# A change to a kernel

A Trainium2 kernel in raw Bass. Each change is traced through the code before it is run; then its result is given, and at the end why.

## The inputs

The reference program's inputs, by name, type and shape:

~~~text
x: float32 [16, 128, 256]
ctx_2048: float32 [16, 128, 256]
g_xattn: float32 [2]
g_ffn: float32 [2]
L0_xattn_time_decay: float32 [256]
L0_xattn_time_first: float32 [256]
L0_ffn_W_q: float32 [256, 128]
L0_ffn_keys: float32 [2, 64, 64]
L0_ffn_down_embed: float32 [512, 256]
L0_ffn_up_embed: float32 [512, 256]
L0_ffn_gate_w: float32 [256, 1024]
L0_ffn_up_w: float32 [256, 1024]
L0_ffn_down_w: float32 [1024, 256]
L1_xattn_Wq: float32 [256, 256]
L1_xattn_Wg: float32 [256, 256]
L1_xattn_bg: float32 [256]
L1_xattn_Wkv: float32 [512, 256]
L1_xattn_Wo: float32 [256, 256]
L1_ffn_expert_bias: float32 [8]
L1_ffn_gate_w: float32 [8, 256]
L1_ffn_w1: float32 [8, 128, 256]
L1_ffn_w2: float32 [8, 256, 128]
L1_ffn_w3: float32 [8, 128, 256]
L1_ffn_sw1: float32 [128, 256]
L1_ffn_sw2: float32 [256, 128]
L1_ffn_sw3: float32 [128, 256]
~~~

## The kernel

This version passes the check below. Parts that the changes do not touch are left out, as marked.

~~~python
from contextlib import ExitStack
import concourse.bass as bass
from concourse import mybir
ALU = mybir.AluOpType
ACT = mybir.ActivationFunctionType
F32 = mybir.dt.float32
F32R = mybir.dt.float32r
BF16 = mybir.dt.bfloat16
U32 = mybir.dt.uint32
AX_X = mybir.AxisListType.X
P = 128
NSEQ = 16
D = 256
C = D // P
GT = 4
GN = GT * P
NG = NSEQ // GT
NK = 64
TOPK = 8
NEXP = 512
EC = NEXP // P
HEADS = 16
HD = D // HEADS
HC = HEADS // C
KVW = P + HC
IC = 1024 // P
NE = 8
LN_EPS = 1e-5
Z_EPS = 1e-6
U_LEAST = -60.0
LOWEST = -3.0e38
BANKS = 6
FIRST_MAINS = 3
GROUPS = [range(FIRST_MAINS), range(FIRST_MAINS, NG)]
TILES = NG * GT
MOST_TILES = FIRST_MAINS * GT
def most_blocks(tiles):
    return (2 * P * tiles + NE * (P - 1)) // P
GROUP_BLOCKS = [most_blocks(len(mains) * GT) for mains in GROUPS]
GROUP_PAIRS = [(n + 1) // 2 for n in GROUP_BLOCKS]
PAIRS = sum(GROUP_PAIRS)
SENDS = 8
LATER = KVW + TOPK * TOPK + (3 + C) * NE + TOPK + C * P + 4 * NK + NE * TILES + MOST_TILES + max(GROUP_BLOCKS) + P
BG_ROW = 32
PAD = P + 1
MAIN_FIRST = [0, 8, 4, 12]
MLP_UNITS = IC + EC
LAG = 3
RING = LAG + 1
UP = 2 * D
PEER_UP = D
UPS = IC * UP + EC * PEER_UP
def block_cols(w):
    return PEER_UP if w >= IC else UP
def block_at(w):
    return min(w, IC) * UP + max(w - IC, 0) * PEER_UP
def pair_of(n):
    return (0, n) if n < GROUP_PAIRS[0] else (1, n - GROUP_PAIRS[0])
def pair_blocks(n):
    grp, i = pair_of(n)
    return min(2, GROUP_BLOCKS[grp] - 2 * i)
def steps(text):
    out = []
    for item in text.split(","):
        kind, g, *which = item.split()
        out += [(kind, int(g), int(part)) for part in which]
    return out
START = """wkv_in 0 0 1, wkv_in 1 0, setup 0 0, wkv_in 1 1, split 0 0, wkv_in 0 2, wkv_out 0 0, wkv_in 1 2,
# ... lines 69 to 73 left out
PLAN = {
# ... lines 75 to 132 left out
LAST = """mlp_out 3 0, attn_in 3 0, send 0 2 3 4, shared 0 0 1, attn_in 3 1, send 0 5 6, attn_in 3 2,
    attn 3 0 1 2 3, send 0 7 8, attn 3 4 5 6 7, send 0 9 10 11, load 0 0 1, shared 1 0 1, attn 3 8, shared 2 0 1, attn 3 9 10,
    moe_in 3 0, blk 0 0, moe_in 3 1, blk 0 1 2, moe_in 3 2, blk 0 3, moe 3 0 1, blk 0 4, place 1 0 1,
    send 1 12 13 14 15, blk 0 5 6 7 8 9 10 11 12 13 14 15 16 17 18, fetch 0 0 1, blk 0 19 20, gather 0 0, fetch 0 2,
    blk 0 21 22, gather 0 1, fetch 0 3, blk 0 23 24, gather 0 2, fetch 0 4, blk 0 25 26, gather 0 3, fetch 0 5,
    shared 3 0 1, gather 0 4, fetch 1 6, gather 0 5, fetch 1 7, gather 1 6 7"""
SCHED = steps(START)
for f in range(NG):
    for part in range(1, MLP_UNITS + 2):
# ... lines 142 to 146 left out
        if part in PLAN[("mlp", f)]:
            SCHED += steps(PLAN[("mlp", f)][part])
SCHED += steps(LAST)
APPLY = {"wkv_in": 1, "route_in": 1, "attn_in": 1, "moe_in": 1, "mlp_in": 0}
TRANSPOSE = {kind: part + 1 for kind, part in APPLY.items()}
XN_ORDER = {s[:2]: n for n, s in enumerate(s for s in SCHED if APPLY.get(s[0]) == s[2])}
SPLIT_ORDER = {s: n for n, s in enumerate(s for s in XN_ORDER if s[0] == "mlp_in")}
STATS_ORDER = {s[:2]: n for n, s in enumerate(s for s in SCHED if s[0] in APPLY and s[0] != "mlp_in" and s[2] == 0)}
ALL_UNITS = [("mlp", f, u) for f in range(NG) for u in range(MLP_UNITS)]
ROUTE_TURN = {s[1]: n for n, s in enumerate(s for s in SCHED if s[0] == "route" and s[2] == 2)}
HID_TURN = {s: n + 1 for n, s in enumerate(s for s in ALL_UNITS if s[2] >= IC)}
def prep_seqs(g):
    return [2 * g, 2 * g + 1, 2 * g + 8, 2 * g + 9]
def main_seqs(f):
    return [MAIN_FIRST[f] + t for t in range(GT)]
def build(nc, io):
    with ExitStack() as ctx:
        def sb(name, shape, dt=F32):
            return ctx.enter_context(nc.sbuf_tensor(name, shape, dt))
        def sem(name):
            return ctx.enter_context(nc.semaphore(name))
        ring = [ctx.enter_context(nc.psum_tensor(f"ring{k}", [P, GN], F32)) for k in range(BANKS)]
        acc = [ctx.enter_context(nc.psum_tensor(f"acc{k}", [P, 2, D], F32)) for k in range(2)]
        x_nat = sb("x_nat", [P, NSEQ, D])
# ... lines 171 to 177 left out
        later = sb("later", [P, LATER])
        at = [0]
        def const(width):
            at[0] += width
            return later[:, at[0] - width:at[0]]
# ... lines 183 to 190 left out
        full_at = const(MOST_TILES)
        block_no = const(max(GROUP_BLOCKS))
        earlier = const(P)
        wq0 = const(C * P).rearrange("p (c m) -> p c m", c=C)
        keys_bd = const(4 * NK).rearrange("p (a m) -> p a m", a=2)
        key_iota = sb("key_iota", [P, NK, TOPK], BF16)
        rank_w = sb("rank_w", [P, TOPK], BF16)
# ... lines 198 to 218 left out
        rstd = sb("rstd", [P, 2, GT])
        v_t = [sb(f"v_t{c}", [P, GN]) for c in range(C)]
        main_a = [sb(f"main_a{c}", [P, 2, GT * PAD]) for c in range(C)]
        main_b = [sb(f"main_b{c}", [P, 2, GN]) for c in range(C)]
        logits_of = [sb(f"logits{k}", [P, 2 * GT, NK]) for k in range(2)]
        top_v = sb("top_v", [P, 8, TOPK])
        top_i = sb("top_i", [P, 8, TOPK], U32)
# ... lines 226 to 236 left out
        k_r = [sb(f"k_r{k}", [P, D]) for k in range(2)]
# ... lines 238 to 244 left out
        q_f = sb("q_f", [P, C, GN])
        gate_s = sb("gate_s", [P, 2, 2 * D])
# ... lines 247 to 264 left out
        row_bias = sb("row_bias", [P, TILES, 2])
        slots = sb("slots", [P, TILES, 2], U32)
        block_e = sb("block_e", [P, 2, max(GROUP_BLOCKS)], U32)
        counts = sb("counts", [P, 3, NE])
        ones = sb("ones", [P, P])
        row_data = sb("row_data", [BG_ROW + 1, GN], F32R)
        bg_h = row_data[BG_ROW:, 0:D].unsqueeze(1)
        bg_l = row_data[BG_ROW:, D:].unsqueeze(1)
        row_sel = sb("row_sel", [BG_ROW + 1, NE], F32R)
        one = row_sel[BG_ROW:, 0:1]
        stage = [sb(f"stage{k}", [P, UP]) for k in range(2)]
        up_l = sb("up_l", [P, UPS], F32R)
        with nc.sbuf_tensor("up_h", [P, UPS], F32R) as up_h:
            pass
        up_e = sb("up_e", [P, UPS])
        w_down = sb("w_down", [P, MLP_UNITS, D])
        x_rows, y_rows = ([nc.dram_tensor(f"{name}_rows{grp}", (n * P, D), F32, kind="Internal").ap()
                           for grp, n in enumerate(GROUP_BLOCKS)] for name in "xy")
        w_shared = stage[0][:, :].rearrange("p (a m) -> p a m", m=P)
        w_shared_down = stage[1][:, 0:D]
        zeros = k_r[0][:, :]
        hid_shared = [kv_sum[:, MAIN_FIRST[g]:MAIN_FIRST[g] + 2, :].rearrange("p b m -> p (b m)")[:, 0:GN]
                      for g in range(NG)]
        free_words = kv_sum[:, MAIN_FIRST[0] + 2:MAIN_FIRST[0] + GT, :].rearrange("p b m -> p (b m)")
        to_send = [main_a[k % 2][:, :, :].rearrange("p s n -> p (s n)")[:, k // 2 * D:(k // 2 + 1) * D]
                   for k in range(SENDS)]
        x_blocks = [main_b[k % 2][:, k // 2, :].rearrange("p (j d) -> p j d", j=2) for k in range(4)]
        x_block_t = [act_s[k][:, :].rearrange("p (c n) -> p c n", c=C) for k in range(2)]
        y_blocks = [act_s[2 + k] for k in range(2)]
        hid_blocks = [rows[:, :, :].rearrange("p r n -> p (r n)") for rows in (pairs, pair_rep)]
        hid_block_t = [pair_d[:, :, :].rearrange("p r n -> p (r n)"), k_r[1][:, :]]
        y_fetched = [q_f, gate_s]
        bank_full = [sem(f"bank_full{k}") for k in range(BANKS)]
        bank_free = [sem(f"bank_free{k}") for k in range(BANKS)]
        small_loaded = sem("small_loaded")
# ... lines 300 to 335 left out
        rows_cleared = sem("rows_cleared")
        row_sent = [sem(f"row_sent{k}") for k in range(SENDS)]
        blocks_loaded = [sem(f"blocks_loaded{k}") for k in range(4)]
        block_tanh = sem("block_tanh")
        y_stored = [sem(f"y_stored{k}") for k in range(2)]
        y_back = [sem(f"y_back{k}") for k in range(2)]
        y_added = sem("y_added")
        zeros_ready = sem("zeros_ready")
# ... lines 344 to 353 left out
        def block_source(w):
            return io["w_mlp"][w] if w < IC else io["w_peer"][w - IC]
        place = {}
        last_xt_read = {}
        def full(eng, key):
            k, n = place[key]
            eng.wait_ge(bank_full[k], n)
            return ring[k]
        def freed(eng, key):
            k, n = place[key]
            eng.wait_ge(bank_free[k], n)
        def weigh_values(eng, g, c):
            ee_a, ee_b, v = ee_a_of[g], ee_b_of[g], v_of[g]
            eng.wait_ge(ctx_loaded[g], 16 * C)
            freed(eng, (("wkv_in", g), "T", c))
            eng.tensor_tensor(ee_b[c][:, 0, :], ee_b[c][:, 1, :], v[c][:, :], ALU.mult)
            va = ee_a[c][:, :, :].rearrange("p s (t j) -> p s t j", t=GT)[:, :, :, 1:]
            return eng.tensor_tensor(va[:, 0], va[:, 1], v[c][:, :].rearrange("p (t j) -> p t j", t=GT), ALU.mult)
        def free_sem(key):
            return bank_free[place[key][0]]
        def unit_of(f, u):
            return f * MLP_UNITS + u
        def hidden_made(eng, n):
            kind, f, u = ALL_UNITS[n]
            if ALL_UNITS[n] in HID_TURN:
                eng.wait_ge(hid_ready, HID_TURN[ALL_UNITS[n]])
            else:
                freed(eng, ((kind, f), "B", u))
        def sent(eng, grp):
            for k in range(SENDS):
                done = sum(1 for g in range(GROUPS[grp][-1] + 1) for n in range(2 * GT) if (g * 2 * GT + n) % SENDS == k)
                eng.wait_ge(row_sent[k], 16 * done)
        def stored(eng, grp):
            done = sum(GROUP_PAIRS[:grp + 1])
            for k in range(2):
                eng.wait_ge(y_stored[k], 16 * ((done - k + 1) // 2))
        def xt_wait(eng, n):
            if n > 0:
                k, turn = place[last_xt_read[n - 1]]
                eng.wait_ge(bank_full[k], turn)
        key_iota_f = act_s[3][:, :]
        bg_f = act_s[0][BG_ROW:BG_ROW + 1, 0:D].unsqueeze(1)
# ... lines 396 to 399 left out
        def _(pe):
            uses = [0]
            def open_bank(key):
                k, n = uses[0] % BANKS, uses[0] // BANKS + 1
                uses[0] += 1
                place[key] = (k, n)
                if n > 1:
                    pe.wait_ge(bank_free[k], n - 1)
                return ring[k]
            def close_bank(key, last):
                last.then_inc(bank_full[place[key][0]], 1)
            def transpose_xn(step):
                n = XN_ORDER[step]
                pe.wait_ge(xn_ready, n + 1)
                for c in range(C):
                    key = (step, "T", c)
                    bank = open_bank(key)
                    for t in range(GT):
                        last = pe.transpose(bank[:, t * P:(t + 1) * P], xn[n % 2][:, t, c * P:(c + 1) * P], ident)
                    close_bank(key, last)
            def three_pass(out, wh, wl, xh, xl, first, final):
                pe.matmul(out, wl, xh, start=first, stop=False, skip_group_check=True)
                pe.matmul(out, wh, xl, start=False, stop=False, skip_group_check=True)
                return pe.matmul(out, wh, xh, start=False, stop=final, skip_group_check=True)
            def block_up(step, name, u, place_of):
                key = (step, name, u)
                bank = open_bank(key)
                first = block_at(u)
                for c in range(C):
                    cols = slice(first + place_of(c) * P, first + (place_of(c) + 1) * P)
                    last = three_pass(bank[:, :], up_h[:, cols], up_l[:, cols], xt_h[:, c, :], xt_l[:, c, :],
                                      c == 0, c == C - 1)
                close_bank(key, last)
                return key
            def down(f, u):
                n = unit_of(f, u)
                if u == 0 and f > 0:
                    pe.wait_ge(acc_free, 2 * f)
                hidden_made(pe, n)
                final = u == MLP_UNITS - 1
                for t in range(GT):
                    tok = slice(t * P, (t + 1) * P)
                    last = pe.matmul(acc[t // 2][:, t % 2, :], act_s[n % RING][:, tok], w_down[:, u, :],
                                     start=u == 0 and t % 2 == 0, stop=final, skip_group_check=True)
                last.then_inc(down_done, 1)
            def shared_down(g):
                pe.wait_ge(acc_free, 2 * (NG + g))
                pe.wait_ge(shared_ready, g + 1)
                for t in range(GT):
                    last = pe.matmul(acc[t // 2][:, t % 2, :], hid_shared[g][:, t * P:(t + 1) * P], w_shared_down,
                                     start=t % 2 == 0, stop=True, skip_group_check=True)
                last.then_inc(down_done, 1)
            def transpose_blocks(n):
                pe.wait_ge(blocks_loaded[n % 4], 16 * (n // 4 + 1))
                key = (("blk", n), "T")
                bank = open_bank(key)
                for c in range(C):
                    for j in range(pair_blocks(n)):
                        last = pe.transpose(bank[:, (c * 2 + j) * P:(c * 2 + j + 1) * P],
                                            x_blocks[n % 4][:, j, c * P:(c + 1) * P], ident)
                close_bank(key, last)
            def block_expert(n, j):
                grp, i = pair_of(n)
                return pe.value_load(block_e[0:1, grp, 2 * i + j:2 * i + j + 1], min_val=0, max_val=NE - 1)
            def block_ups(n, experts):
                freed(pe, (("blk", n), "T"))
                key = (("blk", n), "U")
                bank = open_bank(key)
                for j, e in enumerate(experts):
                    for c in range(C):
                        last = pe.matmul(bank[:, j * 2 * P:(j + 1) * 2 * P], x_block_t[n % 2][:, c, j * P:(j + 1) * P],
                                         up_e[:, bass.ds(e * UP + c * 2 * P, 2 * P)], start=c == 0, stop=c == C - 1)
                close_bank(key, last)
            def transpose_hidden(n):
                freed(pe, (("blk", n), "U"))
                key = (("blk", n), "H")
                bank = open_bank(key)
                for j in range(pair_blocks(n)):
                    last = pe.transpose(bank[:, j * P:(j + 1) * P], hid_blocks[n % 2][:, j * P:(j + 1) * P], ident)
                close_bank(key, last)
            def block_downs(n, experts):
                freed(pe, (("blk", n), "H"))
                key = (("blk", n), "D")
                bank = open_bank(key)
                for j, e in enumerate(experts):
                    last = pe.matmul(bank[:, j * D:(j + 1) * D], hid_block_t[n % 2][:, j * P:(j + 1) * P],
                                     w_down[:, bass.ds(e, 1), :].rearrange("p u d -> p (u d)"), start=True, stop=True)
                close_bank(key, last)
            def spread(step, name, k):
                key = (step, name)
                bank = open_bank(key)
                pe.matmul(bank[:, :], sel_exps[:, k, :], exps_t_l[:, :], start=True, stop=False)
                last = pe.matmul(bank[:, :], sel_exps[:, k, :], exps_t_h[:, :], start=False, stop=True)
                close_bank(key, last)
# ... lines 494 to 496 left out
            def once(name, sem, n):
                if name not in first_use:
                    first_use.add(name)
                    pe.wait_ge(sem, n)
# ... lines 501 to 710 left out
        def _(act):
            def split_high(w):
                first, cols = block_at(w), block_cols(w)
                act.wait_ge(stage_loaded[w % 2], 32 * (w // 2 + 1))
                act.activation(up_h[:, first:first + cols], stage[w % 2][:, 0:cols], ACT.Copy).then_inc(wsplit_h, 1)
            def cast_consts():
                act.wait_ge(later_loaded, 16)
                act.wait_ge(sel_loaded, 64)
                act.activation(key_iota[:, :, :].rearrange("p a b -> p (a b)"), key_iota_f, ACT.Copy)
                act.activation(rank_w[:, :], rank_f, ACT.Copy)
                act.activation(row_sel[:, :], row_sel_f[0:BG_ROW + 1, :], ACT.Copy)
                act.activation(bg_h, bg_f, ACT.Copy)
                act.activation(identb[:, :], ident, ACT.Copy)
                act.activation(sel_picks[:, :, :].rearrange("k c p -> k (c p)"), sel_picks_f, ACT.Copy)
                act.activation(sel_exps[:, :, :].rearrange("k c p -> k (c p)"), sel_exps_f,
                               ACT.Copy).then_inc(casts_ready, 1)
# ... lines 727 to 731 left out
            for kind, g, part in SCHED:
                step = (kind, g)
                ee_a, ee_b = ee_a_of[g], ee_b_of[g]
                if kind == "wkv_in" and part == 2:
# ... lines 736 to 739 left out
                    for c in range(C):
                        bank = full(act, (step, "T", c))
                        act.activation(ee_b[c][:, 1, :], bank[:, :], ACT.Exp, bias=bias_b[:, c:c + 1])
                        act.activation(ee_a[c][:, 1, :].rearrange("p (t s) -> p t s", t=GT)[:, :, 1:],
                                       bank[:, :].rearrange("p (t s) -> p t s", t=GT), ACT.Exp,
                                       bias=bias_a[:, c:c + 1]).then_inc(free_sem((step, "T", c)), 1)
                elif kind == "kv" and part < GT:
                    t = part
# ... lines 748 to 754 left out
                    act.activation(v_x[n % 2][:, :, 0:P], bank[:, D:].rearrange("p (c m) -> p c m", c=C),
                                   ACT.Copy).then_inc(free_sem((step, "K", t)), 1)
                elif kind == "split":
                    split_high(part)
                elif kind == "casts" and part == 0:
                    cast_consts()
                elif kind == "route_in" and part == 2:
                    for c in range(C):
                        bank = full(act, (step, "T", c))
                        act.activation(ee_b[c][:, 1, :], bank[:, :], ACT.Copy).then_inc(free_sem((step, "T", c)), 1)
                elif kind == "route" and part == 0:
                    bank = full(act, (step, "Q"))
                    if g > 1:
                        act.wait_ge(routes_ready, ROUTE_TURN[0 if g == 2 else 2] + 1)
                    act.activation(logits_of[g == 1][:, :, :].rearrange("p a b -> p (a b)"), bank[:, :], ACT.Copy).then_inc(free_sem((step, "Q")), 1)
                elif kind == "route" and part == 1:
                    bank = full(act, (step, "R"))
                    act.activation(logits_of[g == 1][:, :, :].rearrange("p a b -> p (a b)"), bank[:, :],
                                   ACT.Copy).then_inc(free_sem((step, "R")), 1)
                elif kind == "route" and part == 4:
                    act.wait_ge(diff_ready, ROUTE_TURN[g] + 1)
                    act.activation(pair_d[:, :, :], pair_d[:, :, :], ACT.Exp)
                    act.activation(exps[:, g, :, 0:TOPK + NK], exps[:, g, :, 0:TOPK + NK], ACT.Exp).then_inc(exp_ready, 1)
                elif kind == "mlp_in" and part == 2:
                    xt_wait(act, SPLIT_ORDER[step])
                    for c in range(C):
                        bank = full(act, (step, "T", c))
                        act.activation(xt_h[:, c, :], bank[:, :], ACT.Copy).then_inc(high_ready, 1)
                elif kind in ("attn_in", "moe_in") and part == 2:
                    for c in range(C):
                        bank = full(act, (step, "T", c))
                        act.activation(xt_f[:, c, :], bank[:, :], ACT.Copy).then_inc(free_sem((step, "T", c)), 1)
                elif kind == "attn" and part < 2:
                    c = part
# ... lines 789 to 798 left out
                elif kind == "attn" and part == 8:
                    for c in range(C):
                        bank = full(act, (step, "T", c))
                        act.activation(er_s[:, c, :], bank[:, :], ACT.Copy).then_inc(free_sem((step, "T", c)), 1)
                elif kind == "moe" and part == 0:
                    bank = full(act, (step, "S"))
                    act.activation(s_e[:, :, :], bank[:, 0:GT * NE].rearrange("p (t e) -> p t e", t=GT), ACT.Exp,
                                   scale=-1.0).then_inc(free_sem((step, "S")), 1)
                elif kind == "peer_in":
                    bank = full(act, (("peer_in", g), "PT"))
                    act.activation(picks_t[:, :], bank[0:TOPK + NK, 0:GN // 2].bitcast(BF16),
                                   ACT.Copy).then_inc(free_sem((("peer_in", g), "PT")), 1)
                    bank = full(act, (("peer_in", g), "ET"))
                    act.activation(exps_t_h[:, :], bank[0:TOPK + NK + 1, :], ACT.Copy).then_inc(exps_high, 1)
                elif kind == "mlp":
                    u = part - 1
                    if u < MLP_UNITS:
# ... lines 816 to 822 left out
                        if u == IC:
                            hidden_made(act, n - 1)
                            bank = full(act, (step, "EY"))
                            act.activation(host_s[:, 0, :], bank[:, :], ACT.Copy).then_inc(free_sem((step, "EY")), 1)
                elif kind == "moe":
                    bank = full(act, (step, "A"))
                    act.activation(hid_shared[g], bank[:, :], ACT.Tanh, scale=0.5).then_inc(shared_tanh, 1)
                elif kind == "send":
# ... lines 831 to 834 left out
                    for k in range(2):
                        n = 2 * t + k
                        if n >= SENDS:
                            act.wait_ge(row_sent[n % SENDS], 16 * (n // SENDS))
                        act.activation(to_send[n % SENDS], x_nat[:, b, :], ACT.Identity, bias=row_bias[:, t, k:k + 1],
                                       scale=row_scale[:, t, k:k + 1]).then_inc(rows_scaled, 1)
                elif kind == "blk":
                    n = part
                    if n < PAIRS:
# ... lines 844 to 848 left out
                        act.activation(x_block_t[n % 2][:, :, 0:wide],
                                       bank[:, :].rearrange("p (c n) -> p c n", c=C)[:, :, 0:wide],
                                       ACT.Copy).then_inc(free_sem(key), 1)
                    if 1 <= n <= PAIRS:
                        bank = full(act, (("blk", n - 1), "U"))
# ... lines 854 to 859 left out
                    if 2 <= n <= PAIRS + 1:
# ... lines 861 to 864 left out
                        wide = pair_blocks(n - 2) * P
                        act.activation(hid_block_t[n % 2][:, 0:wide], bank[:, 0:wide], ACT.Copy).then_inc(free_sem(key), 1)
                    if n >= 3:
                        key = (("blk", n - 3), "D")
                        bank = full(act, key)
                        if n >= 5:
                            act.wait_ge(y_stored[(n - 3) % 2], 16 * ((n - 3) // 2))
                        wide = pair_blocks(n - 3) * D
                        act.activation(y_blocks[(n - 3) % 2][:, 0:wide], bank[:, 0:wide], ACT.Copy,
                                       scale=gates[:, 3:4]).then_inc(free_sem(key), 1)
        @block.vector
        def _(dve):
            links = [0]
            def link(ins):
                links[0] += 1
                ins.then_inc(dve_link, 1)
                dve.wait_ge(dve_link, links[0])
            def free(key, ins):
                ins.then_inc(free_sem(key), 1)
                freed(dve, key)
# ... lines 885 to 919 left out
            def residual(out, bank, gate):
                return dve.scalar_tensor_tensor(out, bank, gates[:, gate:gate + 1], out, ALU.mult, ALU.add)
            for kind, g, part in SCHED:
# ... lines 923 to 1202 left out
                                      ALU.min).then_inc(slots_ready, 1)
                    dve.wait_ge(slots_ready, g + 1)
                elif kind == "blk":
                    n = part - 1
                    if 0 <= n < PAIRS:
                        wide = pair_blocks(n)
                        bank = full(dve, (("blk", n), "U"))
# ... lines 1210 to 1212 left out
                        link(dve.scalar_tensor_tensor(a, a, 1.0, both[:, :, 0, :], ALU.add, ALU.mult))
                        dve.tensor_tensor(a, both[:, :, 1, :], a, ALU.mult).then_inc(free_sem((("blk", n), "U")), 1)
                elif kind == "gather":
                    q = part
                    b = main_seqs(q // 2)[2 * (q % 2)]
                    out = x_nat[:, b:b + 2, :].rearrange("p t d -> p (t d)")
                    dve.wait_ge(y_back[q % 2], 64 * (q // 2 + 1))
                    link(dve.tensor_tensor(out, out, y_fetched[q % 2][:, 0, :], ALU.add))
                    dve.tensor_tensor(out, out, y_fetched[q % 2][:, 1, :], ALU.add).then_inc(y_added, 1)
        @block.gpsimd
        def _(pool):
            def split_low(w):
                first, cols = block_at(w), block_cols(w)
                low = up_l[:, first:first + cols]
                pool.wait_ge(wsplit_h, w + 1)
                pool.tensor_tensor(low, stage[w % 2][:, 0:cols], up_h[:, first:first + cols].bitcast(F32),
                                   ALU.subtract).then_inc(wsplit_l, 1)
# ... lines 1230 to 1237 left out
            last.then_inc(pool_setup, 1)
            pool.wait_ge(pool_setup, 1)
            for kind, g, part in SCHED:
                step = (kind, g)
                ee_a, ee_b, v = ee_a_of[g], ee_b_of[g], v_of[g]
                if step in STATS_ORDER and part == 0:
                    n = STATS_ORDER[step]
                    pool.wait_ge(var_ready, n + 1)
                    pool.tensor_tensor(rstd[:, n % 2, :], var_eps[:, n % 2, :], minus_half[:, :],
                                       ALU.pow).then_inc(rstd_ready, 1)
                elif kind == "wkv_in" and part == 2:
                    for c in range(g == 0, C):
                        weigh_values(pool, g, c).then_inc(ev_ready, 1)
                elif kind == "wkv_out" and part == 1:
                    for c in range(C):
                        past = ee_a[c][:, 0, :].rearrange("p (t j) -> p t j", t=GT)[:, :, 0:P]
                        own = ee_b[c][:, 0, :].rearrange("p (t j) -> p t j", t=GT)
                        pool.wait_ge(scanned, C * g + c + 1)
                        pool.tensor_tensor(own, past, own, ALU.add).then_inc(past_added, 1)
                elif kind == "wkv_out" and part in (3, 5):
                    c = part // 2 - 1
                    pool.wait_ge(past_added, C * g + c + 1)
                    pool.wait_ge(recip_ready, C * g + c + 1)
                    pool.tensor_tensor(ee_b[c][:, 0, :], ee_b[c][:, 0, :], ee_b[c][:, 1, :],
                                       ALU.mult).then_inc(y_ready, 1)
                elif kind == "split":
                    split_low(part)
                elif kind == "clear":
                    pool.wait_ge(k_ready, NSEQ)
                    pool.memset(zeros, 0.0).then_inc(zeros_ready, 1)
                elif kind == "send":
                    t = part
                    pool.wait_ge(slots_ready, g + 1)
                    pool.wait_ge(rows_cleared, 32)
                    for k in range(2):
                        n = 2 * t + k
                        pool.wait_ge(rows_scaled, n + 1)
                        pool.indirect_dma_start(x_rows[g], bass.IndirectOffsetOnAxis(ap=slots[:, t, k:k + 1], axis=0),
                                                to_send[n % SENDS], None).then_inc(row_sent[n % SENDS], 16)
                elif kind == "fetch":
                    q = part
                    stored(pool, g)
                    if q >= 2:
                        pool.wait_ge(y_added, q - 1)
                    for h in range(2):
                        for k in range(2):
                            pool.indirect_dma_start(
                                y_fetched[q % 2][:, k, h * D:(h + 1) * D], None, y_rows[g],
                                bass.IndirectOffsetOnAxis(ap=slots[:, 2 * q + h, k:k + 1], axis=0)).then_inc(y_back[q % 2], 16)
        @block.sync
        def _(sp):
            def load_x(g):
                for p in range(2):
                    b = prep_seqs(g)[2 * p]
                    sp.dma_start(x_nat[:, b:b + 2, :],
                                 io["x"][b:b + 2].rearrange("b p d -> p b d")).then_inc(x_loaded[g], 16)
            def load_block(w):
                if w >= MLP_UNITS:
                    return
                if w >= 2:
                    sp.wait_ge(wsplit_l, w - 1)
                cols = block_cols(w)
                sp.dma_start(stage[w % 2][:, 0:cols], block_source(w)[:, 0:cols]).then_inc(stage_loaded[w % 2], 16)
                sp.dma_start(w_down[:, w, :], block_source(w)[:, cols:]).then_inc(stage_loaded[w % 2], 16)
            def load_ctx(g):
                for c in range(C):
                    sp.dma_start(v_of[g][c][:, :], io["ctx_t"][g, :, c, :]).then_inc(ctx_loaded[g], 16)
            def load_pair(n):
                if n >= PAIRS:
                    return
                grp, i = pair_of(n)
                sent(sp, grp)
                if n >= 4:
                    full(sp, (("blk", n - 4), "T"))
                wide = pair_blocks(n)
                sp.dma_start(x_blocks[n % 4][:, 0:wide, :],
                             x_rows[grp][i * 2 * P:(i * 2 + wide) * P].rearrange("(j p) d -> p j d", p=P)).then_inc(
                    blocks_loaded[n % 4], 16)
            load_x(0)
# ... lines 1317 to 1328 left out
            for kind, g, part in SCHED:
# ... lines 1330 to 1346 left out
                elif kind == "clear":
                    sp.wait_ge(zeros_ready, 1)
                    for grp, n in enumerate(GROUP_BLOCKS):
                        sp.dma_start(x_rows[grp].rearrange("(p n) d -> p n d", p=P),
                                     zeros.unsqueeze(1).broadcast_to([P, n, D])).then_inc(rows_cleared, 16)
                    sp.wait_ge(wsplit_l, MLP_UNITS)
                    sp.dma_start(stage[0][:, :], io["w_moe"][0][:, 0:UP]).then_inc(shared_loaded, 16)
                    sp.dma_start(w_shared_down, io["w_moe"][0][:, UP:]).then_inc(shared_loaded, 16)
# ... lines 1355 to 1360 left out
                    load_pair(part)
                elif kind == "blk":
                    load_pair(part + 2)
                    if part >= 3:
                        n = part - 3
                        grp, i = pair_of(n)
                        freed(sp, (("blk", n), "D"))
                        wide = pair_blocks(n)
                        sp.dma_start(y_rows[grp][i * 2 * P:(i * 2 + wide) * P].rearrange("(j p) d -> p j d", p=P),
                                     y_blocks[n % 2][:, 0:wide * D].rearrange("p (j d) -> p j d", j=wide)).then_inc(
                            y_stored[n % 2], 16)
                elif kind == "gather":
                    sp.wait_ge(y_added, part + 1)
                    b = main_seqs(part // 2)[2 * (part % 2)]
                    sp.dma_start(io["out"][b:b + 2].rearrange("b p d -> p b d"),
                                 x_nat[:, b:b + 2, :]).then_inc(out_stored, 16)
                    stores += 1
            sp.wait_ge(out_stored, 16 * stores)
def kernel(**inputs):
# ... lines 1380 to 1383 left out
    def chunked(w):
        return np.ascontiguousarray(w.reshape(-1, P, w.shape[-1]).transpose(1, 0, 2))
    def blocks(ups, down):
        up = np.stack(ups).reshape(len(ups), C, P, -1, P).transpose(3, 2, 1, 0, 4)
        return np.concatenate([up.reshape(-1, P, C * len(ups) * P), down.reshape(-1, P, D)], 2)
    def everywhere(v):
        return np.ascontiguousarray(np.broadcast_to(v, (P,) + v.shape))
# ... lines 1391 to 1412 left out
    arrays = {
# ... lines 1414 to 1418 left out
        "later": np.concatenate([
            mask.astype(f32), everywhere(np.repeat(np.arange(TOPK, dtype=f32), TOPK)),
            everywhere(np.arange(NE, dtype=f32)), everywhere(a["L1_ffn_expert_bias"]),
            everywhere(TOPK - np.arange(TOPK, dtype=f32)), score_rows, chunked(a["L1_ffn_gate_w"].T).reshape(P, -1),
            *(everywhere(np.tile(np.minimum(np.arange(GT * len(mains), dtype=f32), 1), NE)) for mains in GROUPS),
            everywhere(P * np.arange(MOST_TILES, dtype=f32)), everywhere(np.arange(max(GROUP_BLOCKS), dtype=f32)),
            np.triu(np.ones((P, P), f32), 1),
            chunked(a["L0_ffn_W_q"]).reshape(P, -1),
            keys_bd.reshape(P, -1)], 1),
        "key_iota": everywhere(np.repeat(np.arange(NK, dtype=f32), TOPK)),
# ... lines 1429 to 1440 left out
    for name, v in arrays.items():
        v = np.ascontiguousarray(v)
        feeds[f"in_{name}"] = v
        io[name] = nc.dram_tensor(f"in_{name}", v.shape, mybir.dt.from_np(v.dtype), kind="ExternalInput").ap()
    io["out"] = nc.dram_tensor("out_x", (NSEQ, P, D), F32, kind="ExternalOutput").ap()
# ... lines 1446 to 1449 left out
~~~

## The check

Each version is built for the chip and then run in the instruction-level simulator with its race detector on. The run must end, and the outputs must be finite and agree with the reference within bounds. A version can fail by a data race, a semaphore race, a deadlock, NaN or inf, wrong values, a read of memory that it has not written, or a refusal by the build. The simulator fills memory that was never written with NaN and refuses most reads of bytes that still belong to an earlier tile. The race detector takes semaphore waits and drains, with what follows from them, as order. Queue order serves between TensorE's matmuls and transposes, except in the row-tile case below; on another engine it does not order a compute instruction's write after an earlier compute instruction's read, whatever the distance. It also counts as data races, when nothing orders them, two engines on one PSUM bank and 32-partition quadrant, reads included; two matmuls from different row tiles of one tiling mode into one bank and quadrant; and two Pool instructions in which different Q7 cores both read or both write the same 16 partitions, the cores being counted from each operand's start partition. A wait on an engine's compute instruction covers its earlier compute instructions. Most reads of SBUF or PSUM bytes last written under another tensor's name are refused, padding included.

## Change 1, to the kernel above

~~~diff
--- before.py
+++ after.py
@@ -40,7 +40,10 @@
 GROUP_PAIRS = [(n + 1) // 2 for n in GROUP_BLOCKS]
 PAIRS = sum(GROUP_PAIRS)
 SENDS = 8
-LATER = KVW + TOPK * TOPK + (3 + C) * NE + TOPK + C * P + 4 * NK + NE * TILES + MOST_TILES + max(GROUP_BLOCKS) + P
+HOMES = 6
+ROW = D + 1
+OUT_ROWS = 2 * P * TILES
+LATER = KVW + TOPK * TOPK + (3 + C) * NE + TOPK + C * P + 4 * NK + NE * TILES + MOST_TILES + max(GROUP_BLOCKS) + P + 2 * TILES
 BG_ROW = 32
 PAD = P + 1
 MAIN_FIRST = [0, 8, 4, 12]
@@ -133,9 +136,10 @@
 LAST = """mlp_out 3 0, attn_in 3 0, send 0 2 3 4, shared 0 0 1, attn_in 3 1, send 0 5 6, attn_in 3 2,
     attn 3 0 1 2 3, send 0 7 8, attn 3 4 5 6 7, send 0 9 10 11, load 0 0 1, shared 1 0 1, attn 3 8, shared 2 0 1, attn 3 9 10,
     moe_in 3 0, blk 0 0, moe_in 3 1, blk 0 1 2, moe_in 3 2, blk 0 3, moe 3 0 1, blk 0 4, place 1 0 1,
-    send 1 12 13 14 15, blk 0 5 6 7 8 9 10 11 12 13 14 15 16 17 18, fetch 0 0 1, blk 0 19 20, gather 0 0, fetch 0 2,
-    blk 0 21 22, gather 0 1, fetch 0 3, blk 0 23 24, gather 0 2, fetch 0 4, blk 0 25 26, gather 0 3, fetch 0 5,
-    shared 3 0 1, gather 0 4, fetch 1 6, gather 0 5, fetch 1 7, gather 1 6 7"""
+    blk 0 5 6, send 1 12, blk 0 7, send 1 13, blk 0 8, send 1 14, blk 0 9, send 1 15, blk 0 10 11 12 13 14 15 16 17 18, fetch 0 0 1,
+    blk 0 19, gather 0 0, fetch 0 2, blk 0 20, gather 0 1, fetch 0 3, blk 0 21, gather 0 2, fetch 0 4, blk 0 22,
+    gather 0 3, fetch 0 5, blk 0 23, gather 0 4, blk 0 24, gather 0 5, blk 0 25 26, shared 3 0 1, fetch 1 6 7,
+    gather 1 6 7"""
 SCHED = steps(START)
 for f in range(NG):
     for part in range(1, MLP_UNITS + 2):
@@ -191,6 +195,7 @@
         full_at = const(MOST_TILES)
         block_no = const(max(GROUP_BLOCKS))
         earlier = const(P)
+        home = const(2 * TILES).rearrange("p (t k) -> p t k", k=2)
         wq0 = const(C * P).rearrange("p (c m) -> p c m", c=C)
         keys_bd = const(4 * NK).rearrange("p (a m) -> p a m", a=2)
         key_iota = sb("key_iota", [P, NK, TOPK], BF16)
@@ -219,7 +224,8 @@
         rstd = sb("rstd", [P, 2, GT])
         v_t = [sb(f"v_t{c}", [P, GN]) for c in range(C)]
         main_a = [sb(f"main_a{c}", [P, 2, GT * PAD]) for c in range(C)]
-        main_b = [sb(f"main_b{c}", [P, 2, GN]) for c in range(C)]
+        main_b_words = sb("main_b", [P, C * 2 * GN + 8])
+        main_b = [main_b_words[:, c * 2 * GN:(c + 1) * 2 * GN].rearrange("p (s n) -> p s n", s=2) for c in range(C)]
         logits_of = [sb(f"logits{k}", [P, 2 * GT, NK]) for k in range(2)]
         top_v = sb("top_v", [P, 8, TOPK])
         top_i = sb("top_i", [P, 8, TOPK], U32)
@@ -265,6 +271,7 @@
         row_bias = sb("row_bias", [P, TILES, 2])
         slots = sb("slots", [P, TILES, 2], U32)
         block_e = sb("block_e", [P, 2, max(GROUP_BLOCKS)], U32)
+        block_home = sb("block_home", [P, HOMES, 2], U32)
         counts = sb("counts", [P, 3, NE])
         ones = sb("ones", [P, P])
         row_data = sb("row_data", [BG_ROW + 1, GN], F32R)
@@ -278,22 +285,24 @@
             pass
         up_e = sb("up_e", [P, UPS])
         w_down = sb("w_down", [P, MLP_UNITS, D])
-        x_rows, y_rows = ([nc.dram_tensor(f"{name}_rows{grp}", (n * P, D), F32, kind="Internal").ap()
-                           for grp, n in enumerate(GROUP_BLOCKS)] for name in "xy")
+        x_rows = [nc.dram_tensor(f"x_rows{grp}", (n * P, ROW), F32, kind="Internal").ap()
+                  for grp, n in enumerate(GROUP_BLOCKS)]
+        y_rows = nc.dram_tensor("y_rows", (OUT_ROWS, D), F32, kind="Internal").ap()
         w_shared = stage[0][:, :].rearrange("p (a m) -> p a m", m=P)
         w_shared_down = stage[1][:, 0:D]
-        zeros = k_r[0][:, :]
+        spare_row = v_t[0][:, 0:ROW]
         hid_shared = [kv_sum[:, MAIN_FIRST[g]:MAIN_FIRST[g] + 2, :].rearrange("p b m -> p (b m)")[:, 0:GN]
                       for g in range(NG)]
         free_words = kv_sum[:, MAIN_FIRST[0] + 2:MAIN_FIRST[0] + GT, :].rearrange("p b m -> p (b m)")
-        to_send = [main_a[k % 2][:, :, :].rearrange("p s n -> p (s n)")[:, k // 2 * D:(k // 2 + 1) * D]
+        to_send = [main_a[k % 2][:, :, :].rearrange("p s n -> p (s n)")[:, k // 2 * ROW:(k // 2 + 1) * ROW]
                    for k in range(SENDS)]
-        x_blocks = [main_b[k % 2][:, k // 2, :].rearrange("p (j d) -> p j d", j=2) for k in range(4)]
+        x_blocks = [main_b_words[:, k * 2 * ROW:(k + 1) * 2 * ROW].rearrange("p (j d) -> p j d", j=2) for k in range(4)]
         x_block_t = [act_s[k][:, :].rearrange("p (c n) -> p c n", c=C) for k in range(2)]
         y_blocks = [act_s[2 + k] for k in range(2)]
         hid_blocks = [rows[:, :, :].rearrange("p r n -> p (r n)") for rows in (pairs, pair_rep)]
         hid_block_t = [pair_d[:, :, :].rearrange("p r n -> p (r n)"), k_r[1][:, :]]
-        y_fetched = [q_f, gate_s]
+        y_fetched = [words[:, :, :].rearrange("p h n -> p (h n)").rearrange("p (t k d) -> p t k d", t=2, k=2)
+                     for words in (q_f, gate_s)]
         bank_full = [sem(f"bank_full{k}") for k in range(BANKS)]
         bank_free = [sem(f"bank_free{k}") for k in range(BANKS)]
         small_loaded = sem("small_loaded")
@@ -336,8 +345,9 @@
         rows_cleared = sem("rows_cleared")
         row_sent = [sem(f"row_sent{k}") for k in range(SENDS)]
         blocks_loaded = [sem(f"blocks_loaded{k}") for k in range(4)]
+        home_ready = sem("home_ready")
         block_tanh = sem("block_tanh")
-        y_stored = [sem(f"y_stored{k}") for k in range(2)]
+        y_sent = [sem(f"y_sent{k}") for k in range(2)]
         y_back = [sem(f"y_back{k}") for k in range(2)]
         y_added = sem("y_added")
         zeros_ready = sem("zeros_ready")
@@ -383,10 +393,11 @@
             for k in range(SENDS):
                 done = sum(1 for g in range(GROUPS[grp][-1] + 1) for n in range(2 * GT) if (g * 2 * GT + n) % SENDS == k)
                 eng.wait_ge(row_sent[k], 16 * done)
-        def stored(eng, grp):
-            done = sum(GROUP_PAIRS[:grp + 1])
+        def y_done(eng, n):
             for k in range(2):
-                eng.wait_ge(y_stored[k], 16 * ((done - k + 1) // 2))
+                blocks = sum(pair_blocks(m) for m in range(k, n, 2))
+                if blocks:
+                    eng.wait_ge(y_sent[k], 16 * blocks)
         def xt_wait(eng, n):
             if n > 0:
                 k, turn = place[last_xt_read[n - 1]]
@@ -836,7 +847,8 @@
                         n = 2 * t + k
                         if n >= SENDS:
                             act.wait_ge(row_sent[n % SENDS], 16 * (n // SENDS))
-                        act.activation(to_send[n % SENDS], x_nat[:, b, :], ACT.Identity, bias=row_bias[:, t, k:k + 1],
+                        act.activation(to_send[n % SENDS][:, D:].bitcast(U32), home[:, t, k:k + 1], ACT.Copy)
+                        act.activation(to_send[n % SENDS][:, 0:D], x_nat[:, b, :], ACT.Identity, bias=row_bias[:, t, k:k + 1],
                                        scale=row_scale[:, t, k:k + 1]).then_inc(rows_scaled, 1)
                 elif kind == "blk":
                     n = part
@@ -868,7 +880,8 @@
                         key = (("blk", n - 3), "D")
                         bank = full(act, key)
                         if n >= 5:
-                            act.wait_ge(y_stored[(n - 3) % 2], 16 * ((n - 3) // 2))
+                            blocks = sum(pair_blocks(m) for m in range((n - 3) % 2, n - 3, 2))
+                            act.wait_ge(y_sent[(n - 3) % 2], 16 * blocks)
                         wide = pair_blocks(n - 3) * D
                         act.activation(y_blocks[(n - 3) % 2][:, 0:wide], bank[:, 0:wide], ACT.Copy,
                                        scale=gates[:, 3:4]).then_inc(free_sem(key), 1)
@@ -1203,6 +1216,13 @@
                                       ALU.min).then_inc(slots_ready, 1)
                     dve.wait_ge(slots_ready, g + 1)
                 elif kind == "blk":
+                    n = part
+                    if n < PAIRS:
+                        dve.wait_ge(blocks_loaded[n % 4], 16 * (n // 4 + 1))
+                        if n >= HOMES:
+                            y_done(dve, n - HOMES + 1)
+                        dve.tensor_copy(block_home[:, n % HOMES, 0:pair_blocks(n)].unsqueeze(2),
+                                        x_blocks[n % 4][:, 0:pair_blocks(n), D:].bitcast(U32)).then_inc(home_ready, 1)
                     n = part - 1
                     if 0 <= n < PAIRS:
                         wide = pair_blocks(n)
@@ -1215,10 +1235,10 @@
                 elif kind == "gather":
                     q = part
                     b = main_seqs(q // 2)[2 * (q % 2)]
-                    out = x_nat[:, b:b + 2, :].rearrange("p t d -> p (t d)")
-                    dve.wait_ge(y_back[q % 2], 64 * (q // 2 + 1))
-                    link(dve.tensor_tensor(out, out, y_fetched[q % 2][:, 0, :], ALU.add))
-                    dve.tensor_tensor(out, out, y_fetched[q % 2][:, 1, :], ALU.add).then_inc(y_added, 1)
+                    out = x_nat[:, b:b + 2, :]
+                    dve.wait_ge(y_back[q % 2], 16 * (q // 2 + 1))
+                    link(dve.tensor_tensor(out, out, y_fetched[q % 2][:, :, 0, :], ALU.add))
+                    dve.tensor_tensor(out, out, y_fetched[q % 2][:, :, 1, :], ALU.add).then_inc(y_added, 1)
         @block.gpsimd
         def _(pool):
             def split_low(w):
@@ -1264,7 +1284,9 @@
                     split_low(part)
                 elif kind == "clear":
                     pool.wait_ge(k_ready, NSEQ)
-                    pool.memset(zeros, 0.0).then_inc(zeros_ready, 1)
+                    pool.memset(spare_row[:, 0:D], 0.0)
+                    pool.iota(spare_row[:, D:].bitcast(U32), [[0, 1]], base=OUT_ROWS,
+                              channel_multiplier=1).then_inc(zeros_ready, 1)
                 elif kind == "send":
                     t = part
                     pool.wait_ge(slots_ready, g + 1)
@@ -1274,16 +1296,16 @@
                         pool.wait_ge(rows_scaled, n + 1)
                         pool.indirect_dma_start(x_rows[g], bass.IndirectOffsetOnAxis(ap=slots[:, t, k:k + 1], axis=0),
                                                 to_send[n % SENDS], None).then_inc(row_sent[n % SENDS], 16)
-                elif kind == "fetch":
-                    q = part
-                    stored(pool, g)
-                    if q >= 2:
-                        pool.wait_ge(y_added, q - 1)
-                    for h in range(2):
-                        for k in range(2):
-                            pool.indirect_dma_start(
-                                y_fetched[q % 2][:, k, h * D:(h + 1) * D], None, y_rows[g],
-                                bass.IndirectOffsetOnAxis(ap=slots[:, 2 * q + h, k:k + 1], axis=0)).then_inc(y_back[q % 2], 16)
+                elif kind == "blk" and part >= 3:
+                    n = part - 3
+                    grp, i = pair_of(n)
+                    pool.wait_ge(home_ready, n + 1)
+                    freed(pool, (("blk", n), "D"))
+                    for j in range(pair_blocks(n)):
+                        pool.indirect_dma_start(
+                            y_rows, bass.IndirectOffsetOnAxis(ap=block_home[:, n % HOMES, j:j + 1], axis=0),
+                            y_blocks[n % 2][:, j * D:(j + 1) * D], None, bounds_check=OUT_ROWS - 1,
+                            oob_is_err=False).then_inc(y_sent[n % 2], 16)
         @block.sync
         def _(sp):
             def load_x(g):
@@ -1309,6 +1331,7 @@
                 sent(sp, grp)
                 if n >= 4:
                     full(sp, (("blk", n - 4), "T"))
+                    sp.wait_ge(home_ready, n - 3)
                 wide = pair_blocks(n)
                 sp.dma_start(x_blocks[n % 4][:, 0:wide, :],
                              x_rows[grp][i * 2 * P:(i * 2 + wide) * P].rearrange("(j p) d -> p j d", p=P)).then_inc(
@@ -1347,8 +1370,8 @@
                 elif kind == "clear":
                     sp.wait_ge(zeros_ready, 1)
                     for grp, n in enumerate(GROUP_BLOCKS):
-                        sp.dma_start(x_rows[grp].rearrange("(p n) d -> p n d", p=P),
-                                     zeros.unsqueeze(1).broadcast_to([P, n, D])).then_inc(rows_cleared, 16)
+                        sp.dma_start(x_rows[grp].rearrange("(n p) d -> p n d", p=P),
+                                     spare_row.unsqueeze(1).broadcast_to([P, n, ROW])).then_inc(rows_cleared, 16)
                     sp.wait_ge(wsplit_l, MLP_UNITS)
                     sp.dma_start(stage[0][:, :], io["w_moe"][0][:, 0:UP]).then_inc(shared_loaded, 16)
                     sp.dma_start(w_shared_down, io["w_moe"][0][:, UP:]).then_inc(shared_loaded, 16)
@@ -1361,14 +1384,14 @@
                     load_pair(part)
                 elif kind == "blk":
                     load_pair(part + 2)
-                    if part >= 3:
-                        n = part - 3
-                        grp, i = pair_of(n)
-                        freed(sp, (("blk", n), "D"))
-                        wide = pair_blocks(n)
-                        sp.dma_start(y_rows[grp][i * 2 * P:(i * 2 + wide) * P].rearrange("(j p) d -> p j d", p=P),
-                                     y_blocks[n % 2][:, 0:wide * D].rearrange("p (j d) -> p j d", j=wide)).then_inc(
-                            y_stored[n % 2], 16)
+                elif kind == "fetch":
+                    q = part
+                    y_done(sp, sum(GROUP_PAIRS[:g + 1]))
+                    if q >= 2:
+                        sp.wait_ge(y_added, q - 1)
+                    rows = slice(q * 4 * P, (q + 1) * 4 * P)
+                    sp.dma_start(y_fetched[q % 2].rearrange("p t k d -> p (t k) d"),
+                                 y_rows[rows].rearrange("(a p) d -> p a d", p=P)).then_inc(y_back[q % 2], 16)
                 elif kind == "gather":
                     sp.wait_ge(y_added, part + 1)
                     b = main_seqs(part // 2)[2 * (part % 2)]
@@ -1422,7 +1445,7 @@
             everywhere(TOPK - np.arange(TOPK, dtype=f32)), score_rows, chunked(a["L1_ffn_gate_w"].T).reshape(P, -1),
             *(everywhere(np.tile(np.minimum(np.arange(GT * len(mains), dtype=f32), 1), NE)) for mains in GROUPS),
             everywhere(P * np.arange(MOST_TILES, dtype=f32)), everywhere(np.arange(max(GROUP_BLOCKS), dtype=f32)),
-            np.triu(np.ones((P, P), f32), 1),
+            np.triu(np.ones((P, P), f32), 1), np.arange(P, dtype=f32)[:, None] + P * np.arange(2 * TILES, dtype=f32),
             chunked(a["L0_ffn_W_q"]).reshape(P, -1),
             keys_bd.reshape(P, -1)], 1),
         "key_iota": everywhere(np.repeat(np.arange(NK, dtype=f32), TOPK)),
~~~

### Trace

1. The diff in order.
 - `LATER` grows by 2*TILES = 32 columns; `HOMES`, `ROW` = 257 and `OUT_ROWS` = 4096 are new.
 - `LAST` interleaves `send 1` with `blk`, moves the gathers, and puts `shared 3` and `fetch 1` after `blk 26`.
 - `home` is a view of `later`; `main_b` becomes views of one tensor; `block_home` is new.
 - `x_rows` has 257 columns; `y_rows` is one 4096-row tensor; `zeros` becomes `spare_row` in `v_t[0]`; `to_send`, `x_blocks` and `y_fetched` get new layouts.
 - `y_stored` becomes `y_sent`, `home_ready` is new, and `y_done` replaces `stored`.
 - ACT writes a home column; DVE copies homes; Pool scatters y rows; SP fetches plainly and clears with `spare_row`.
 - The host adds 32 columns to `later`.

2. Shapes. `main_a` has 2*4*129 = 1032 words per partition; `to_send` ends at 4*257 = 1028. `main_b_words` has 2*2*512+8 = 2056, and `x_blocks` ends at 4*514 = 2056. `q_f` and `gate_s` hold 1024 = 2*2*256. Growth is 32+8+12 words, 208 bytes, too small to need a total. All views stay under their tensor's own name.

3. Does `home` line up with the host data? `const` takes it after `earlier` and before `wq0`; the host puts the new array after `np.triu` and before `L0_ffn_W_q`. Its value is p + 128*(2t+k), float32. ACT passed `later_loaded` in `cast_consts`. The last value is 127+128*31 = 4095, inside 4096 rows.

4. Number path. ACT writes `to_send[...][:, D:].bitcast(U32)` from fp32, so an integer is stored; DMAs move the bits; DVE copies U32 to U32. The Trainium skill's VectorE page says integer operands are exact only below 2^24, and 4096+127 is far below. Transposes read columns 0 to 255 only, so the index column never enters a matmul.

5. Unused rows. Pool memsets columns 0:256 of `spare_row` and iota writes 4096+p in column 256. The two outputs are disjoint and start at partition 0; `zeros_ready` on the second covers the first. SP clears with `(n p) d -> p n d`: 31 and 15 blocks, every row named once. Spare indices exceed `bounds_check=OUT_ROWS - 1`, and `oob_is_err=False` makes them skipped.

6. Does `v_t[0]` still have a user at `clear`? The printed user is `weigh_values`; its last reads are covered by Pool's `scanned` wait in `wkv_out 3 1`, before `clear`, and `pool.wait_ge(k_ready, NSEQ)` follows every sequence's kv work, hence the context loads. Whether another user exists is partly left out; none is printed.

7. Send order. The two ACT writes sit after the `row_sent` wait for n >= 8, and only the second raises `rows_scaled`, which covers the first. For n = 8 the wait is 16, for the last, n = 31, it is 48. The first eight sends rely on lines 831 to 834, left out; the tensors are the same `main_a`.

8. Loads. GROUP_BLOCKS: 4088//128 = 31 and 2040//128 = 15; pairs 16 and 8, PAIRS 24. Pairs 15 and 23 have one block. `load_pair(4)` waits for T of pair 0 and `home_ready` 1, so both readers of slot 0 are done; pair 23 waits for `home_ready` 20, pair 19's copy. DVE's `blocks_loaded` wait for pair n therefore cannot be met by pair n+4's load.

9. `block_home` reuse. At n = 6 DVE calls `y_done(dve, 1)`: 32 on `y_sent[0]`, nothing on `y_sent[1]`. At n = 23 it covers pairs 0 to 17. Can increments of a later pair fill a count? Pair m+2's scatter needs D of m+2 freed, and ACT frees it after waiting for all same-parity blocks through m. The two DMAs within a pair are counted only together. The same ACT wait protects `y_blocks`; the offsets are covered by `home_ready` n+1.

10. Could the new DVE waits close a cycle? At part n, DVE needs load n (SP part n-2) and scatters through pair n-6 (Pool part n-3), both earlier in the schedule. At part 0, `load 0 0 1` comes first and needs sends of tiles 0 to 11, all earlier; 24 sends give 48 per semaphore. Group 1 loads begin with pair 16 at SP part 14, after `send 1 15`, which follows part 9. Pool's part 6 wants D of pair 3, which needs nothing from send 12. No cycle appears.

11. Tail. `fetch 0` waits for 16*16 = 256 on `y_sent[0]` and 16*15 = 240 on `y_sent[1]`, pair 15 being scattered at Pool part 18. SP waits there after issuing load 20. Its `gather 0` wait needs DVE past part 19, load 19 having been issued at part 17. `gather 3` needs DVE past part 22, loaded at SP part 20. Fetches 6 and 7 wait for `y_added` 5 and 6, after gather 5. Each fetch is one DMA, so DVE's 16*(q//2+1) is right.

12. Values. Fetch row (4q+a)*128+p with a = 2t+k equals home for tile 2q+t and choice k; `y_fetched[q % 2][:, :, k, :]` is [128, 2, 256], matching `out`. Shared residuals for mains 0 to 2 precede gathers 0 to 5; `shared 3` precedes gathers 6 and 7. Its write to `x_nat` follows ACT's reads in send 1 through the D frees, scatter completion and `y_back`.

13. Does `fetch 0` race with group 1 scatters in the shared `y_rows`? Fetch 0 reads rows 0 to 3071; pairs 16 to 23 carry homes 3072 to 4095 or indices that are skipped. The bytes are disjoint, as are those of any two scatters, because homes are unique. Whether a scatter is taken as the whole tensor is not shown; the existing sends put unordered scatters into one `x_rows` tensor on one queue, which only partly answers it.

14. Removed names: the printed uses of `stored`, `y_stored` and `zeros` are all replaced. `y_done` for 24 pairs before fetch 6 covers the final scatters.

15. Weighing. No certain fault appears. The riskiest access is the scatter from `y_blocks` through `block_home`, closed by `pool.wait_ge(home_ready, n + 1)`, `freed(pool, ...)` and the `y_sent` waits. Remaining doubt lies in unseen users of `v_t` and the treatment of `y_rows` scatters beside fetches. The forecast is a pass.

Verdict before the run: it passes the check (chance of passing: 73 in 100).

### Result

The version passed the check.

## Why change 1 passed

A near version failed with a data race:

~~~text
RaceCondition: Single-core race (core 0)
WRITE(y_rows) without proper synchronization with prior op WRITE(y_rows) that updates y_sent0 to 208, but this WRITE only waited on y_sent0 >= 192. Both are SDMA packets (numbered per (queue, engine) ring, over the whole run, in the order their producers registered them): prior is packet #56 on SWDGE queue 0 (qPoolDynamic) engine 7; current is packet #57 on SWDGE queue 0 (qPoolDynamic) engine 7: same ring (engine 7), but no packet from #56 up to (not including) #57 carries DMB or WB, and a bit on the later packet itself orders nothing before it. Remedy: DMB or WB on the earlier packet (or one  [cut]
[cut]
~~~

From that version to this one (the hunks that bear on the fault; 5 others are left out):

~~~diff
--- before.py
+++ after.py
@@ -286,5 +288,5 @@
         x_rows = [nc.dram_tensor(f"x_rows{grp}", (n * P, ROW), F32, kind="Internal").ap()
                   for grp, n in enumerate(GROUP_BLOCKS)]
-        y_rows = nc.dram_tensor("y_rows", (OUT_ROWS + P, D), F32, kind="Internal").ap()
+        y_rows = nc.dram_tensor("y_rows", (OUT_ROWS, D), F32, kind="Internal").ap()
         w_shared = stage[0][:, :].rearrange("p (a m) -> p a m", m=P)
         w_shared_down = stage[1][:, 0:D]
@@ -1290,9 +1300,11 @@
                     n = part - 3
                     grp, i = pair_of(n)
+                    pool.wait_ge(home_ready, n + 1)
                     freed(pool, (("blk", n), "D"))
                     for j in range(pair_blocks(n)):
                         pool.indirect_dma_start(
-                            y_rows, bass.IndirectOffsetOnAxis(ap=x_blocks[n % 4][:, j, D:].bitcast(U32), axis=0),
-                            y_blocks[n % 2][:, j * D:(j + 1) * D], None).then_inc(y_sent[n % 2], 16)
+                            y_rows, bass.IndirectOffsetOnAxis(ap=block_home[:, n % HOMES, j:j + 1], axis=0),
+                            y_blocks[n % 2][:, j * D:(j + 1) * D], None, bounds_check=OUT_ROWS - 1,
+                            oob_is_err=False).then_inc(y_sent[n % 2], 16)
         @block.sync
         def _(sp):
~~~

The new scatter could break most easily where blocks carry unfilled rows. The clear puts `base=OUT_ROWS` plus p, 4096 to 4223, in the index column of every row, and sends overwrite only routed rows. Two blocks whose lane p is unfilled therefore hold the same index.

In the near version `y_rows` had `OUT_ROWS + P` rows and the scatter had no bound, so both blocks wrote row 4096+p. The message gives WRITE against WRITE on `y_rows`, the prior raising `y_sent0` to 208 and the current having waited for 192. 192 is twelve blocks, pairs 0, 2, 4, 6, 8 and 10, the count ACT awaits before pair 12's `y_blocks`. 208 is pair 12's first block, so the current write is likely its second, issued with no wait between.

Here `bounds_check=OUT_ROWS - 1, oob_is_err=False` skips these rows. Valid homes, p + 128*(2t+k), are unique, so no two scatters share a byte.

The deciding rule, that ring order does not order two DMA writes, comes from the message; the Trainium skill's DMA page agrees. On a chip the near collision would spoil only spare rows that no fetch reads (not run).

The new `block_home` copies are held by `home_ready` and `y_done`.

The trace in hindsight. The forecast was right. Step 5 decided it: spare indices exceed the bound and are skipped. Step 13 completed it, since unique homes keep any two scatters disjoint. Step 15 named the scatter from `y_blocks` through `block_home` as the riskiest access, and the waits it lists are sound, but the near version's scatter broke on spare-row overlap. Recounted: 31 and 15 blocks, 16 and 8 pairs, waits of 256 and 240, fetch rows 0 to 3071 against homes from 3072. The pass settles, for the checker, step 13's doubt about scatters beside fetches and step 6's about other users of `v_t[0]`. Steps 6, 7 and 12 rested partly on left-out lines: the kv work, the start of `send`, and the shared residual.

To carry over. When a change scatters padded blocks by stored index, check where the padding rows go: if two DMAs can write one dummy row with no completion wait between them, that is a write race even on one ring, unless a bound skips those rows.
